# A change to a kernel

A Trainium2 kernel in raw Bass. Each change is traced through the code before it is run; then its result is given, and at the end why.

## The inputs

From the reference program:

~~~python
kernel_name = 'mk_cond_resid_d2_seqx_r2_b13ec0'
~~~

The reference program's inputs, by name, type and shape:

~~~text
x: float32 [8, 1024, 512]
cond_512: float32 [8, 256]
L0_cond_weight: float32 [512, 512]
L0_cond_bias: float32 [512]
L0_cond_affine_w: float32 [512, 256]
L0_cond_affine_b: float32 [512]
L1_cond_k_aff_w: float32 [512, 256]
L1_cond_k_aff_b: float32 [512]
L1_cond_k_w: float32 [512, 512]
L1_cond_k_b: float32 [512]
L1_cond_o_aff_w: float32 [512, 256]
L1_cond_o_aff_b: float32 [512]
L1_cond_o_w: float32 [512, 512]
L1_cond_o_b: float32 [512]
~~~

## The kernel

This version passes the check below. Parts that the changes do not touch are left out, as marked.

~~~python
from contextlib import ExitStack
import concourse.bass as bass
from concourse import mybir
F32 = mybir.dt.float32
F32R = mybir.dt.float32r
ALU = mybir.AluOpType
ACT = mybir.ActivationFunctionType
AX_X = mybir.AxisListType.X
P = 128
HEADS = 16
EPS = 1e-8
CLAMP = 256.0
DMA = 16
def build(nc, xT, condT, wT, affT, aff_b, lin_b, block_ones, token_mask, head_diag, dim_eye, outT):
    F, NT = xT.shape
    SD, B = condT.shape
    HD = F // HEADS
    KB = F // P
    SB = SD // P
    HR = P // HD
    T = 256
    N = NT // T
    PER_BATCH = NT // B // T
    R = P // HD
    TB = T // R
    TG = P // HEADS
    NG = T // TG
    QS = 8
    CT = 4
    PB = 512 // P
    NPB = QS // PB
    DEPTH = 4
    NX1 = DEPTH + 2
    FIRST_LOOP = DEPTH + 2
    NLB = 4
    GAIN = (float(SD) ** -0.5, 1.0, 1.0)
    SCALE = float(HD) ** -0.5
    WARM_STYLES, WARM_L0 = 9, 10
    L0, K, O = range(3)
    assert HR == R == CT == 4 and TG == 8 and NG == 32 and TB == 2 * CT * QS
    xT_v = xT.rearrange("(k p) t -> p k t", p=P)
    outT_v = outT.rearrange("(k p) t -> p k t", p=P)
    with ExitStack() as ctx:
        def sb(name, shape, dt=F32):
            return ctx.enter_context(nc.sbuf_tensor(name, [P] + shape, dt))
        def ps(name, shape):
            return ctx.enter_context(nc.psum_tensor(name, [P] + shape, F32))
        def sem(name):
            return ctx.enter_context(nc.semaphore(name))
        w_hi = [sb(f"w_hi{l}", [KB, F], F32R) for l in range(3)]
        w_lo = [sb(f"w_lo{l}", [KB, F], F32R) for l in range(3)]
        style = [sb(f"style{l}", [KB, B]) for l in range(3)]
        style_sq = [sb(f"style_sq{l}", [KB, HD]) for l in range(3)]
        style_t = sb("style_t", [KB, HD])
        demod = [sb(f"demod{l}", [KB, B]) for l in range(3)]
        norm = [sb(f"norm{l}", [KB, HD]) for l in range(3)]
        norm_t = sb("norm_t", [KB, HD])
        affb_sb = [sb(f"affb{l}", [KB]) for l in range(3)]
        bias_sb = [sb(f"bias{l}", [KB]) for l in range(3)]
        cond_sb = sb("cond", [SB, HD])
        eps_sb = sb("eps", [1])
        tok_mask = sb("tok_mask", [TG])
# ... lines 63 to 79 left out
        y_sb = sb("y", [HEADS, 2, TB // 2])
        yr_sb = sb("yr", [KB, T])
        y_hi, y_lo = sb("y_hi", [2, KB, T], F32R), sb("y_lo", [2, KB, T], F32R)
        o_sb = sb("o", [2, KB, T])
        k_dram = nc.dram_tensor("k_turned", (2, F, T), F32).ap()
        v_dram = nc.dram_tensor("v_turned", (2, P, TB * HEADS), F32).ap()
        y_dram = nc.dram_tensor("y_turned", (2, F, T), F32).ap()
        def halves(t, a, b, n=2):
            names = [f"d{d}" for d in range(len(t.shape) - 1)]
            flat = t.rearrange(f"p {' '.join(names)} -> p ({' '.join(names)})")
            return [flat[:, h * a * b:(h + 1) * a * b].rearrange("p (a b) -> p a b", a=a) for h in range(n)]
        aff_v = [halves(t, SB, F, 1)[0] for t in (o_sb[:, 0], y_sb[:, :, :, :], yr_sb[:, :, :])]
        w_raw = halves(p_bd[:, :, :, :], KB, F) + halves(v_sb[:, :, :, :], KB, F, 1)
        w_sq = [halves(t, KB, F, 1)[0] for t in (x1_sb[:, 1:3], kx_sb[:, :], o_sb[:, :])]
        parts = (KB, 2, 2)
        lin_ps = ps("lin_ps", [NLB, 512])
        s_ps = ps("s_ps", [2, 512])
        y_ps = ps("y_ps", [NPB, 512])
        ld_w = [[sem(f"ld_w{l}_{h}") for h in range(parts[l])] for l in range(3)]
        ld_cond, ld_small = sem("ld_cond"), sem("ld_small")
        ld_aff = [sem(f"ld_aff{l}") for l in range(3)]
        ld_x = [sem(f"ld_x{i}") for i in range(2)]
        ld_kbd = sem("ld_kbd")
        v_out_landed, v_in_landed = sem("v_out_landed"), sem("v_in_landed")
        k_out_landed, k_in_landed = sem("k_out_landed"), sem("k_in_landed")
        y_out_landed, y_in_landed = sem("y_out_landed"), sem("y_in_landed")
        st_o = [sem(f"st_o{i}") for i in range(2)]
        g_eps, g_pad, g_warm, g_zero = sem("g_eps"), sem("g_pad"), sem("g_warm"), sem("g_zero")
        v_odd = sem("v_odd")
        pe_style, v_stt, v_style = sem("pe_style"), sem("v_stt"), sem("v_style")
        v_ssq, a_wsq = sem("v_ssq"), sem("a_wsq")
        pe_norm, a_norm, v_nt, v_demod = sem("pe_norm"), sem("a_norm"), sem("v_nt"), sem("v_demod")
        a_whi, v_wlo = sem("a_whi"), sem("v_wlo")
        pe_lin, a_lin = sem("pe_lin"), sem("a_lin")
        a_xhi, v_xlo = sem("a_xhi"), sem("v_xlo")
        v_clip, v_x1 = sem("v_clip"), sem("v_x1")
        a_x1hi, v_x1lo = sem("a_x1hi"), sem("v_x1lo")
        v_krhs, v_v = sem("v_krhs"), sem("v_v")
        pe_s, a_even, v_sc = sem("pe_s"), sem("a_even"), sem("v_sc")
        v_max, v_sub, a_exp = sem("v_max"), sem("v_sub"), sem("a_exp")
        v_sum, v_rcp, v_prob, v_pt = sem("v_sum"), sem("v_rcp"), sem("v_prob"), sem("v_pt")
        v_pbd, a_pbd = sem("v_pbd"), sem("a_pbd")
        pe_pv, a_y = sem("pe_pv"), sem("a_y")
        a_yhi, v_ylo = sem("a_yhi"), sem("v_ylo")
        v_out = sem("v_out")
        def blocks(l, c, ms=range(KB)):
            return [("lin", l, c, m) for m in ms]
        def one(step, c):
            return [(step, c)]
        def split_done(l, h):
            return sum(parts[:l]) + h + 1
        last = N - 1
        def pe_steps(i):
            return blocks(L0, i) + blocks(O, i - 4) + blocks(K, i) + one("pv", i - 2) + one("scores", i - 1)
        pe_program = (
            [("warm", WARM_STYLES)] + one("styles", L0) + [("warm", WARM_L0)] + blocks(L0, 0, [0, 1]) + one("norms", L0)
            + blocks(L0, 0, [2]) + one("styles", K) + blocks(L0, 0, [3]) + blocks(L0, 1) + one("norms", K)
            + blocks(K, 0) + one("styles", O) + blocks(L0, 2) + blocks(K, 1) + one("norms", O) + blocks(L0, 3)
            + one("scores", 0)
            + blocks(K, 2) + blocks(L0, 4) + one("pv", 0) + one("scores", 1) + blocks(K, 3) + blocks(L0, 5)
            + one("pv", 1) + one("scores", 2) + blocks(O, 0) + blocks(K, 4) + one("pv", 2) + one("scores", 3)
            + blocks(O, 1) + blocks(K, 5) + one("pv", 3) + one("scores", 4))
        pe_program += [step for i in range(FIRST_LOOP, last - 1) for step in pe_steps(i)]
        pe_program += (
            blocks(L0, last - 1) + blocks(O, last - 5, [0, 1]) + blocks(K, last - 1) + blocks(L0, last)
            + one("pv", last - 3) + one("scores", last - 2) + blocks(K, last) + blocks(O, last - 5, [2, 3])
            + one("scores", last - 1) + blocks(O, last - 4, [0, 1]) + one("pv", last - 2) + blocks(O, last - 4, [2, 3])
            + blocks(O, last - 3, [0]) + one("scores", last) + one("pv", last - 1) + blocks(O, last - 3, [1, 2, 3])
            + blocks(O, last - 2, [0, 1]) + one("pv", last) + blocks(O, last - 2, [2, 3]) + blocks(O, last - 1)
            + blocks(O, last))
        block_no = {}
        for step in pe_program:
            if step[0] == "lin":
                block_no[step[1:]] = len(block_no)
        def done(l, c, m):
            return block_no[(l, c, m)] + 1
        block = ctx.enter_context(nc.Block())
        @block.sync
        def _(sp):
            def load_x(c):
                if c >= 2:
                    sp.wait_ge(v_x1, 2 * (c - 1))
                sp.dma_start(x_sb[:, c % 2], xT_v[:, :, c * T:(c + 1) * T]).then_inc(ld_x[c % 2], DMA)
            def load_affine(l):
                sp.dma_start(aff_v[l], affT[l].rearrange("(s p) f -> p s f", p=P)).then_inc(ld_aff[l], DMA)
            def load_affine_bias(l):
                sp.dma_start(affb_sb[l][:], aff_b[l]).then_inc(ld_aff[l], DMA)
            def load_weights(l, h):
                ks = slice(h * KB // parts[l], (h + 1) * KB // parts[l])
                sp.dma_start(w_raw[l][:, ks], wT[l].rearrange("(k p) f -> p k f", p=P)[:, ks]).then_inc(
                    ld_w[l][h], DMA)
            def k_to_dram(c):
                sp.wait_ge(a_lin, done(K, c, KB - 1))
                if c >= 2:
                    sp.wait_ge(k_in_landed, DMA * HR * (c - 1))
                sp.dma_start(k_dram[c % 2].rearrange("(k p) t -> p k t", p=P), kx_sb[:, c % 2]).then_inc(
                    k_out_landed, DMA)
            def k_from_dram(c):
                sp.wait_ge(k_out_landed, DMA * (c + 1))
                if c:
                    sp.wait_ge(v_krhs, c)
                for r in range(R):
                    t0 = (r % 2 * 2 + r // 2) * TB
                    sp.dma_start(k_st[HD * r:HD * (r + 1)],
                                 k_dram[c % 2].rearrange("(n d) t -> d n t", d=HD)[:, :, t0:t0 + TB]
                                 ).then_inc(k_in_landed, DMA)
            def spread_k(c):
                if c == 0:
                    sp.wait_ge(g_zero, 1)
                sp.wait_ge(v_krhs, c + 1)
                for r in range(R):
                    sp.dma_start(k_bd[HD * r:HD * (r + 1), r], k_rhs[HD * r:HD * (r + 1)]).then_inc(ld_kbd, DMA)
            def v_to_dram(c):
                sp.wait_ge(v_krhs, c + 1)
                if c >= 2:
                    sp.wait_ge(v_in_landed, DMA * CT * (c - 1))
                sp.dma_start(v_dram[c % 2], k_rhs[:, :, :].rearrange("p w n -> p (w n)")).then_inc(v_out_landed, DMA)
            def v_from_dram(c):
                sp.wait_ge(v_out_landed, DMA * (c + 1))
                if c:
                    sp.wait_ge(v_v, c)
                src = v_dram[c % 2].rearrange("(r d) (c s) -> d r c s", d=HD, c=CT)
                for ct in range(CT):
                    sp.dma_start(k_v[HD * ct:HD * (ct + 1)].rearrange("p r x n -> p r (x n)"),
                                 src[:, :, ct]).then_inc(v_in_landed, DMA)
            def y_to_dram(c):
                sp.wait_ge(a_y, 2 * (c + 1))
                if c >= 2:
                    sp.wait_ge(y_in_landed, DMA * (c - 1))
                for j in range(HR):
                    sp.dma_start(y_dram[c % 2].rearrange("(n d) t -> d n t", d=HD)[:, :, j * TB:(j + 1) * TB],
                                 y_sb[HD * j:HD * (j + 1), :, :, :].rearrange("p n l s -> p n (l s)")
                                 ).then_inc(y_out_landed, DMA)
            def y_from_dram(c):
                sp.wait_ge(y_out_landed, DMA * HR * (c + 1))
                if c:
                    sp.wait_ge(a_yhi, 2 * c)
                    sp.wait_ge(v_ylo, 2 * c)
                sp.dma_start(yr_sb[:, :, :], y_dram[c % 2].rearrange("(k p) t -> p k t", p=P)).then_inc(
                    y_in_landed, DMA)
            def store(c, h, parts):
                ks = slice(h * KB // parts, (h + 1) * KB // parts)
                sp.wait_ge(v_out, 2 * c + 2 * (h + 1) // parts)
                sp.dma_start(outT_v[:, ks, c * T:(c + 1) * T], o_sb[:, c % 2, ks]).then_inc(st_o[c % 2], DMA)
            load_affine(L0)
            sp.dma_start(cond_sb[:, :, 0:B], condT.rearrange("(s p) b -> p s b", p=P)).then_inc(ld_cond, DMA)
            load_affine_bias(L0)
            load_x(0)
            for h in range(parts[L0]):
                load_weights(L0, h)
            load_x(1)
# ... lines 231 to 233 left out
            for l in (K, O):
                load_affine(l)
                load_affine_bias(l)
                for h in range(parts[l]):
                    load_weights(l, h)
            load_x(2)
# ... lines 240 to 276 left out
            for i in range(FIRST_LOOP, last - 1):
                k_to_dram(i - 1)
                k_from_dram(i - 1)
                y_to_dram(i - 3)
                v_from_dram(i - 2)
                y_from_dram(i - 3)
                load_x(i + 2)
                spread_k(i - 1)
                v_to_dram(i - 1)
                store(i - 4, 0, 1)
            k_to_dram(last - 2)
            k_from_dram(last - 2)
            y_to_dram(last - 4)
            v_from_dram(last - 3)
            y_from_dram(last - 4)
            spread_k(last - 2)
            v_to_dram(last - 2)
            k_to_dram(last - 1)
            k_from_dram(last - 1)
            v_from_dram(last - 2)
            y_to_dram(last - 3)
            spread_k(last - 1)
            y_from_dram(last - 3)
            v_to_dram(last - 1)
            k_to_dram(last)
            k_from_dram(last)
            v_from_dram(last - 1)
            store(last - 5, 0, 1)
            spread_k(last)
            y_to_dram(last - 2)
            v_to_dram(last)
            y_from_dram(last - 2)
            v_from_dram(last)
            store(last - 4, 0, 1)
            y_to_dram(last - 1)
            y_from_dram(last - 1)
            store(last - 3, 0, 1)
            y_to_dram(last)
            y_from_dram(last)
            store(last - 2, 0, 1)
            store(last - 1, 0, 1)
            for h in range(2):
                store(last, h, 2)
            for b in range(2):
                sp.wait_ge(st_o[b], DMA * (len(range(b, N, 2)) + (b == last % 2)))
        @block.gpsimd
        def _(pool):
            pool.memset(p_turned[:, 0:TG, :], 0.0).then_inc(g_warm, 1)
            pool.memset(cond_sb[:, :, B:HD], 0.0).then_inc(g_pad, 1)
            for l in range(3):
                pool.memset(style_sq[l][:, :, B:HD], 0.0).then_inc(g_pad, 1)
            pool.memset(eps_sb[:, :], EPS).then_inc(g_eps, 1)
            pool.memset(k_bd[:, :, :, :], 0.0).then_inc(g_zero, 1)
        @block.tensor
        def _(pe):
            operands = {L0: (x_hi, x_lo), K: (x1_hi, x1_lo)}
            split = {L0: (a_xhi, v_xlo), K: (a_x1hi, v_x1lo), O: (a_yhi, v_ylo)}
            def linear(l, c, m):
# ... lines 335 to 352 left out
                mm.then_inc(pe_lin, 1)
            def warm(n):
                pe.wait_ge(g_warm, 1)
                idle = p_turned[:, 0:TG, :].rearrange("p g h -> p (g h)")
                for _ in range(n):
                    pe.matmul(s_ps[:, 0, 0:P], idle, idle, start=True, stop=True)
            def columns_turned(t, k):
                return t[:, k].rearrange("p (m j i) -> p j m i", j=4, i=HD)
            def styles(l):
                pe.wait_ge(ld_aff[l], DMA * 2)
                if l == 0:
                    pe.wait_ge(ld_cond, DMA)
                    pe.wait_ge(g_pad, 1)
                for s in range(SB):
                    for j in range(4):
                        mm = pe.matmul(y_ps[HD * j:HD * (j + 1), 0, l * P:(l + 1) * P], cond_sb[:, s, :],
                                       columns_turned(aff_v[l], s)[:, j], start=(s == 0), stop=(s == SB - 1))
                mm.then_inc(pe_style, 1)
            def norms(l):
                pe.wait_ge(v_ssq, l + 1)
                pe.wait_ge(a_wsq, l + 1)
                pe.wait_ge(g_pad, l + 2)
                for k in range(KB):
                    for j in range(4):
                        mm = pe.matmul(y_ps[HD * j:HD * (j + 1), 1, l * P:(l + 1) * P], style_sq[l][:, k, :],
                                       columns_turned(w_sq[l], k)[:, j], start=(k == 0), stop=(k == KB - 1))
                mm.then_inc(pe_norm, 1)
            def scores(c):
                pe.wait_ge(ld_kbd, DMA * R * (c + 1))
                if c:
# ... lines 383 to 391 left out
                mm.then_inc(pe_s, 1)
            def pv(c):
                pe.wait_ge(v_pbd, c + 1)
                pe.wait_ge(a_pbd, TG // 2 * (c + 1))
# ... lines 396 to 398 left out
                else:
                    pe.wait_ge(a_y, 2 * c)
                for q in range(QS):
                    for j in range(4):
# ... lines 403 to 412 left out
        def _(act):
            evacuated = []
            def evacuate(l, c, m, out):
                evacuated.append((l, c, m))
                assert done(l, c, m) == len(evacuated)
                act.wait_ge(pe_lin, done(l, c, m))
                b = c // PER_BATCH
                if c == 0 and m == 0:
                    act.wait_ge(v_demod, l + 1)
                src = lin_ps[:, block_no[(l, c, m)] % NLB, 0:T]
                if l == O:
                    src = src.rearrange("p (j l s) -> p j l s", j=4, l=2)
                act.activation(out, src, ACT.Identity, bias=bias_sb[l][:, m:m + 1],
                               scale=demod[l][:, m, b:b + 1]).then_inc(a_lin, 1)
            def hi_part(l, c, h, out, src, raised):
                b = c // PER_BATCH
                if c == 0:
                    act.wait_ge(v_style, l + 1)
                for k in range(h * KB // 2, (h + 1) * KB // 2):
                    a = act.activation(out[:, k], src[:, k], ACT.Copy, scale=style[l][:, k, b:b + 1])
                a.then_inc(raised, 1)
            def x_hi_of(c, h):
                act.wait_ge(ld_x[c % 2], DMA * (c // 2 + 1))
                if c >= 2:
                    act.wait_ge(pe_lin, done(L0, c - 1 if c > 2 else 0, KB - 1))
                hi_part(L0, c, h, y_hi[:, 1] if c == 1 else x_hi, x_sb[:, c % 2], a_xhi)
            def weights_hi(l, h):
                ks = slice(h * KB // parts[l], (h + 1) * KB // parts[l])
                act.wait_ge(ld_w[l][h], DMA)
                act.activation(w_hi[l][:, ks], w_raw[l][:, ks], ACT.Copy).then_inc(a_whi, 1)
            def weights_squared(l):
                act.activation(w_sq[l], w_raw[l], ACT.Square).then_inc(a_wsq, 1)
            def roots(l):
                act.wait_ge(pe_norm, l + 1)
                act.activation(norm[l][:].rearrange("p m b -> p (m b)"), y_ps[:, 1, l * P:(l + 1) * P], ACT.Sqrt,
                               bias=eps_sb[:, 0:1]).then_inc(a_norm, 1)
                if l == O:
                    act.preload_act_table_set("natural_log_exp_and_others")
# ... lines 451 to 460 left out
            act.wait_ge(g_eps, 1)
            roots(L0)
            act.wait_ge(ld_small, DMA * SMALL)
            def x1_hi_of(c, h):
                if c and h == 0:
                    act.wait_ge(pe_lin, done(K, c - 1, KB - 1))
                act.wait_ge(v_x1, 2 * c + h + 1)
                hi_part(K, c, h, x1_hi, x1_sb[:, c % NX1], a_x1hi)
            def y_hi_of(c, h):
                act.wait_ge(y_in_landed, DMA * (c + 1))
                if c >= 2:
                    act.wait_ge(pe_lin, done(O, c - 2, KB - 1))
                hi_part(O, c, h, y_hi[:, c % 2], yr_sb, a_yhi)
            def even_scores(c):
                if c == 0:
                    act.wait_ge(v_wlo, split_done(O, 1))
                    act.wait_ge(v_odd, 1)
                else:
                    act.wait_ge(v_pt, c)
                act.wait_ge(pe_s, c + 1)
                act.activation(sc[:], s_ps[:, :, :].rearrange("p x (g o n) -> p (x g) o n", o=2, n=HEADS)[:, :, 0],
                               ACT.Copy, scale=odd_mask[:, 0:1]).then_inc(a_even, 1)
            def evacuate_y(c, l):
                if c and l == 0:
                    act.wait_ge(y_out_landed, DMA * HR * c)
                act.wait_ge(pe_pv, c + 1)
                act.activation(y_sb[:, :, l].rearrange("p h (c q) -> p h c q", c=CT),
                               y_ps[:, :, :].rearrange("p b (q c l h) -> p l h c (b q)", c=CT, l=2, h=HEADS)[:, l],
                               ACT.Copy).then_inc(a_y, 1)
            def exponentials(c):
                act.wait_ge(v_sub, c + 1)
                act.activation(sc[:], sc[:], ACT.Exp, scale=SCALE).then_inc(a_exp, 1)
            def spread_some(c, t):
                act.wait_ge(v_pt, c + 1)
                act.wait_ge(pe_pv, c)
                act.activation(p_bd[:, :, TG // 2 + t, :], p_turned[:], ACT.Copy,
                               scale=tok_mask[:, TG // 2 + t:TG // 2 + t + 1]).then_inc(a_pbd, 1)
            def l0_out(c, m):
                if m == 0 and c >= NX1:
                    act.wait_ge(v_out, 2 * (c - NX1 + 1))
                evacuate(L0, c, m, x1_sb[:, c % NX1, m])
            def k_out(c, m):
                if m == 0 and c >= 2:
                    act.wait_ge(k_out_landed, DMA * (c - 1))
                evacuate(K, c, m, kx_sb[:, c % 2, m])
            def o_out(c, m):
                if m == 0 and c >= 2:
                    act.wait_ge(st_o[c % 2], DMA * (c // 2))
                evacuate(O, c, m, o_sb[:, c % 2, m].rearrange("p (l j s) -> p j l s", l=2, j=4))
            def act_steps(i):
                c0, c1, c2, c3, c4 = range(i, i - 5, -1)
                return [
                    (c2, even_scores), (c0, l0_out, 0), (c2, exponentials), (c0, l0_out, 1), (c0, l0_out, 2),
                    (c0, x1_hi_of, 0), (c0, l0_out, 3), (c4, o_out, 0), (c0, x1_hi_of, 1), (c2, spread_some, 0),
                    (c4, o_out, 1), (c2, spread_some, 1), (i + 1, x_hi_of, 0), (c4, o_out, 2), (c2, spread_some, 2),
                    (i + 1, x_hi_of, 1), (c4, o_out, 3), (c2, spread_some, 3), (c0, k_out, 0), (c3, y_hi_of, 0),
                    (c0, k_out, 1), (c3, y_hi_of, 1), (c0, k_out, 2), (c0, k_out, 3), (c2, evacuate_y, 0),
                    (c2, evacuate_y, 1)]
            act_head = [
# ... lines 520 to 522 left out
                (0, k_out, 1), (0, k_out, 2), (0, k_out, 3), (O, weights_hi, 0), (2, l0_out, 0), (1, x1_hi_of, 0),
                (2, l0_out, 1), (1, x1_hi_of, 1), (2, l0_out, 2), (O, weights_hi, 1), (2, l0_out, 3),
                (O, weights_squared), (3, x_hi_of, 0), (1, k_out, 0), (3, x_hi_of, 1), (1, k_out, 1), (1, k_out, 2),
                (1, k_out, 3), (O, roots), (2, x1_hi_of, 0), (2, x1_hi_of, 1), (3, l0_out, 0), (3, l0_out, 1),
                (3, l0_out, 2), (3, l0_out, 3), (4, x_hi_of, 0), (4, x_hi_of, 1),
                (0, even_scores), (2, k_out, 0), (0, exponentials), (2, k_out, 1),
                (2, k_out, 2), (2, k_out, 3), (3, x1_hi_of, 0), (3, x1_hi_of, 1), (4, l0_out, 0), (0, spread_some, 0),
                (0, spread_some, 1), (0, spread_some, 2), (0, spread_some, 3), (4, l0_out, 1), (4, l0_out, 2),
                (4, l0_out, 3), (5, x_hi_of, 0), (5, x_hi_of, 1), (0, evacuate_y, 0), (0, evacuate_y, 1),
                (1, even_scores), (3, k_out, 0), (1, exponentials), (3, k_out, 1), (3, k_out, 2), (3, k_out, 3),
                (4, x1_hi_of, 0), (4, x1_hi_of, 1), (5, l0_out, 0), (1, spread_some, 0), (1, spread_some, 1),
                (1, spread_some, 2), (1, spread_some, 3), (5, l0_out, 1), (5, l0_out, 2), (5, l0_out, 3),
                (0, y_hi_of, 0), (0, y_hi_of, 1), (1, evacuate_y, 0), (1, evacuate_y, 1), (2, even_scores),
                (0, o_out, 0), (2, exponentials), (0, o_out, 1), (0, o_out, 2), (0, o_out, 3), (6, x_hi_of, 0),
                (6, x_hi_of, 1), (4, k_out, 0), (2, spread_some, 0), (2, spread_some, 1), (2, spread_some, 2),
                (2, spread_some, 3), (4, k_out, 1), (4, k_out, 2), (4, k_out, 3), (5, x1_hi_of, 0), (5, x1_hi_of, 1),
                (2, evacuate_y, 0), (2, evacuate_y, 1), (3, even_scores), (1, y_hi_of, 0), (1, y_hi_of, 1),
                (1, o_out, 0), (3, exponentials), (1, o_out, 1), (1, o_out, 2), (1, o_out, 3), (5, k_out, 0),
                (3, spread_some, 0), (3, spread_some, 1), (3, spread_some, 2), (3, spread_some, 3), (5, k_out, 1),
                (5, k_out, 2), (5, k_out, 3), (3, evacuate_y, 0), (3, evacuate_y, 1), (2, y_hi_of, 0),
                (2, y_hi_of, 1)]
            act_tail = [
                (last - 3, even_scores), (last - 1, l0_out, 0), (last - 3, exponentials), (last - 1, l0_out, 1),
                (last - 1, l0_out, 2), (last - 1, x1_hi_of, 0), (last - 1, l0_out, 3), (last - 5, o_out, 0),
                (last - 1, x1_hi_of, 1), (last - 3, spread_some, 0), (last - 3, spread_some, 1), (last - 5, o_out, 1),
                (last - 3, spread_some, 2), (last - 3, spread_some, 3), (last, x_hi_of, 0), (last, x_hi_of, 1),
                (last - 1, k_out, 0), (last - 4, y_hi_of, 0), (last - 1, k_out, 1), (last - 4, y_hi_of, 1),
                (last - 1, k_out, 2), (last - 1, k_out, 3), (last, l0_out, 0), (last, l0_out, 1), (last, l0_out, 2),
                (last, x1_hi_of, 0), (last, l0_out, 3), (last, x1_hi_of, 1), (last - 3, evacuate_y, 0),
                (last - 3, evacuate_y, 1), (last - 2, even_scores), (last, k_out, 0), (last - 2, exponentials),
                (last, k_out, 1), (last, k_out, 2), (last, k_out, 3), (last - 5, o_out, 2), (last - 5, o_out, 3),
                (last - 3, y_hi_of, 0), (last - 3, y_hi_of, 1), (last - 2, spread_some, 0),
                (last - 2, spread_some, 1), (last - 2, spread_some, 2), (last - 2, spread_some, 3),
                (last - 1, even_scores), (last - 4, o_out, 0), (last - 4, o_out, 1), (last - 1, exponentials),
                (last - 2, evacuate_y, 0), (last - 2, evacuate_y, 1), (last - 4, o_out, 2), (last - 4, o_out, 3),
                (last - 1, spread_some, 0), (last - 1, spread_some, 1), (last - 1, spread_some, 2),
                (last - 1, spread_some, 3), (last - 3, o_out, 0), (last, even_scores), (last - 1, evacuate_y, 0),
                (last - 1, evacuate_y, 1), (last, exponentials), (last - 3, o_out, 1), (last - 3, o_out, 2),
                (last - 2, y_hi_of, 0), (last - 2, y_hi_of, 1), (last - 3, o_out, 3), (last, spread_some, 0),
                (last, spread_some, 1), (last, spread_some, 2), (last, spread_some, 3), (last - 2, o_out, 0),
                (last - 2, o_out, 1), (last, evacuate_y, 0), (last, evacuate_y, 1), (last - 1, y_hi_of, 0),
                (last - 1, y_hi_of, 1), (last - 2, o_out, 2), (last - 2, o_out, 3), (last - 1, o_out, 0),
                (last - 1, o_out, 1), (last - 1, o_out, 2), (last - 1, o_out, 3), (last, y_hi_of, 0),
                (last, y_hi_of, 1), (last, o_out, 0), (last, o_out, 1), (last, o_out, 2), (last, o_out, 3)]
            for c, step, *args in act_head + [s for i in range(FIRST_LOOP, last - 1) for s in act_steps(i)] + act_tail:
                step(c, *args)
        @block.vector
        def _(dve):
            def lo_part(l, c, h, out, src, hi, made, raised):
                b = c // PER_BATCH
                dve.wait_ge(made, 2 * c + h + 1)
                for k in range(h * KB // 2, (h + 1) * KB // 2):
                    v = dve.scalar_tensor_tensor(out=out[:, k], in0=src[:, k], scalar=style[l][:, k, b:b + 1],
                                                 in1=hi[:, k], op0=ALU.mult, op1=ALU.subtract)
                v.then_inc(raised, 1)
            def x_lo_of(c, h):
                hi, lo = (y_hi[:, 1], y_lo[:, 1]) if c == 1 else (x_hi, x_lo)
                lo_part(L0, c, h, lo, x_sb[:, c % 2], hi, a_xhi, v_xlo)
            def x1_lo_of(c, h):
                lo_part(K, c, h, x1_lo, x1_sb[:, c % NX1], x1_hi, a_x1hi, v_x1lo)
            def y_lo_of(c, h):
                lo_part(O, c, h, y_lo[:, c % 2], yr_sb, y_hi[:, c % 2], a_yhi, v_ylo)
            def style_of(l):
                dve.wait_ge(pe_style, l + 1)
                dve.transpose(style_t[:].rearrange("p m b -> p (m b)"), y_ps[:, 0, l * P:(l + 1) * P]).then_inc(v_stt, 1)
                dve.wait_ge(v_stt, l + 1)
                dve.scalar_tensor_tensor(
                    out=style[l][:], in0=style_t[:, :, 0:B], scalar=GAIN[l],
                    in1=affb_sb[l][:].unsqueeze(2).to_broadcast([P, KB, B]),
                    op0=ALU.mult, op1=ALU.add).then_inc(v_style, 1)
                dve.wait_ge(v_style, l + 1)
                dve.tensor_tensor(style_sq[l][:, :, 0:B], style[l][:], style[l][:], ALU.mult).then_inc(v_ssq, 1)
            def weights_lo(l, h):
                ks = slice(h * KB // parts[l], (h + 1) * KB // parts[l])
                dve.wait_ge(a_whi, split_done(l, h))
                dve.tensor_tensor(w_lo[l][:, ks], w_raw[l][:, ks], w_hi[l][:, ks], ALU.subtract).then_inc(v_wlo, 1)
            def demod_of(l):
                dve.wait_ge(a_norm, l + 1)
                dve.transpose(norm_t[:].rearrange("p m b -> p (m b)"),
                              norm[l][:].rearrange("p m b -> p (m b)")).then_inc(v_nt, 1)
                dve.wait_ge(v_nt, l + 1)
                dve.reciprocal(demod[l][:], norm_t[:, :, 0:B]).then_inc(v_demod, 1)
# ... lines 605 to 615 left out
            dve.tensor_reduce(out=odd_mask[:], in_=tok_mask[:].rearrange("p (a o) -> p o a", o=2), axis=AX_X,
                              op=ALU.add).then_inc(v_odd, 1)
            def turn_k(c):
                dve.wait_ge(k_in_landed, DMA * R * (c + 1))
                if c:
                    dve.wait_ge(pe_s, c)
                    dve.wait_ge(v_out_landed, DMA * c)
                dve.tensor_copy(k_rhs[:].rearrange("p (c x q) n -> p c x q n", c=CT, x=2),
                                k_st[:].rearrange("p n (x c q) -> p c x q n", x=2, c=CT)).then_inc(v_krhs, 1)
            def turn_v(c):
                if c == 0:
                    dve.wait_ge(a_wsq, 3)
                    dve.wait_ge(v_wlo, split_done(O, 1))
                dve.wait_ge(v_in_landed, DMA * CT * (c + 1))
                if c >= 2:
                    dve.wait_ge(pe_pv, c - 1)
                for hi in range(2):
                    v = dve.transpose(v_sb[:, c % 2, hi * NG // 2:(hi + 1) * NG // 2],
                                      k_v[:, 2 * hi:2 * hi + 2].rearrange("p l x n -> p x l n"))
                v.then_inc(v_v, 1)
            def make_x1(c, h):
                x1h = x1_sb[:, c % NX1, h * half:(h + 1) * half]
                dve.wait_ge(a_lin, done(L0, c, (h + 1) * half - 1))
                dve.tensor_scalar(x1h, x1h, CLAMP, -CLAMP, ALU.min, ALU.max).then_inc(v_clip, 1)
                dve.wait_ge(v_clip, 2 * c + h + 1)
                dve.tensor_tensor(x1h, x1h, x_sb[:, c % 2, h * half:(h + 1) * half], ALU.add).then_inc(v_x1, 1)
            def merge_scores(c):
                dve.wait_ge(a_even, c + 1)
                odd = s_ps[:, :, :].rearrange("p x (g o n) -> p (x g) o n", o=2, n=HEADS)[:, :, 1]
                dve.scalar_tensor_tensor(out=sc[:], in0=odd, scalar=odd_mask[:, 1:2], in1=sc[:],
                                         op0=ALU.mult, op1=ALU.add).then_inc(v_sc, 1)
            def subtract_maxima(c):
                dve.wait_ge(v_sc, c + 1)
                dve.tensor_reduce(out=mx[:], in_=sc[:], axis=AX_X, op=ALU.max).then_inc(v_max, 1)
                dve.wait_ge(v_max, c + 1)
                dve.tensor_tensor(sc[:], sc[:], mx[:].unsqueeze(2).to_broadcast([P, NG, HEADS]),
                                  ALU.subtract).then_inc(v_sub, 1)
            def finish(c, h):
                oh = o_sb[:, c % 2, h * half:(h + 1) * half]
                dve.wait_ge(a_lin, done(O, c, (h + 1) * half - 1))
                dve.tensor_tensor(oh, oh, x1_sb[:, c % NX1, h * half:(h + 1) * half], ALU.add).then_inc(v_out, 1)
            half = KB // 2
            def normalise(c):
                dve.wait_ge(a_exp, c + 1)
                dve.tensor_reduce(out=total[:], in_=sc[:], axis=AX_X, op=ALU.add).then_inc(v_sum, 1)
# ... lines 661 to 669 left out
                dve.transpose(p_turned[:].rearrange("p g h -> p (g h)"),
                              sc[:].rearrange("p g h -> p (g h)")).then_inc(v_pt, 1)
            def spread_probabilities(c):
                dve.wait_ge(v_pt, c + 1)
                dve.wait_ge(pe_pv, c)
                for t in range(TG // 2):
                    v = dve.tensor_scalar(p_bd[:, :, t, :], p_turned[:], tok_mask[:, t:t + 1], None, ALU.mult)
                v.then_inc(v_pbd, 1)
            def dve_steps(i):
                c0, c1, c2, c3, c4 = range(i, i - 5, -1)
                return [
                    (c2, merge_scores), (c2, subtract_maxima), (c0, make_x1, 0), (c2, normalise), (c0, make_x1, 1),
                    (c0, x1_lo_of, 0), (c1, turn_k), (c0, x1_lo_of, 1), (c2, spread_probabilities), (c4, finish, 0),
                    (c2, turn_v), (c4, finish, 1), (i + 1, x_lo_of, 0), (i + 1, x_lo_of, 1), (c3, y_lo_of, 0),
                    (c3, y_lo_of, 1)]
            dve_head = [
                (K, style_of), (0, make_x1, 0), (K, weights_lo, 0), (0, make_x1, 1), (0, x1_lo_of, 0),
                (K, weights_lo, 1), (0, x1_lo_of, 1), (1, make_x1, 0), (K, demod_of), (1, make_x1, 1),
                (2, x_lo_of, 0), (2, x_lo_of, 1), (O, style_of), (1, x1_lo_of, 0), (1, x1_lo_of, 1),
                (O, weights_lo, 0), (2, make_x1, 0), (O, weights_lo, 1), (2, make_x1, 1), (3, x_lo_of, 0),
                (3, x_lo_of, 1), (0, turn_k), (O, demod_of),
                (2, x1_lo_of, 0), (2, x1_lo_of, 1), (3, make_x1, 0), (3, make_x1, 1),
                (4, x_lo_of, 0), (4, x_lo_of, 1), (0, merge_scores), (0, subtract_maxima), (1, turn_k),
                (0, normalise), (0, turn_v), (3, x1_lo_of, 0), (3, x1_lo_of, 1), (0, spread_probabilities),
                (4, make_x1, 0), (4, make_x1, 1), (5, x_lo_of, 0), (5, x_lo_of, 1), (2, turn_k), (1, merge_scores),
                (1, subtract_maxima), (1, normalise), (1, turn_v), (4, x1_lo_of, 0), (4, x1_lo_of, 1),
                (1, spread_probabilities), (5, make_x1, 0), (5, make_x1, 1), (0, y_lo_of, 0), (0, y_lo_of, 1),
                (2, merge_scores), (2, subtract_maxima), (3, turn_k), (2, normalise), (0, finish, 0), (6, x_lo_of, 0),
                (6, x_lo_of, 1), (0, finish, 1), (2, spread_probabilities), (2, turn_v), (5, x1_lo_of, 0),
                (5, x1_lo_of, 1), (1, y_lo_of, 0), (1, y_lo_of, 1), (3, merge_scores), (3, subtract_maxima),
                (3, normalise), (1, finish, 0), (4, turn_k), (1, finish, 1), (3, spread_probabilities), (3, turn_v),
                (2, y_lo_of, 0), (2, y_lo_of, 1)]
            dve_tail = [
                (last - 3, merge_scores), (last - 3, subtract_maxima), (last - 1, make_x1, 0), (last - 3, normalise),
                (last - 1, make_x1, 1), (last - 1, x1_lo_of, 0), (last - 2, turn_k), (last - 1, x1_lo_of, 1),
                (last - 3, spread_probabilities), (last - 3, turn_v), (last - 5, finish, 0), (last, x_lo_of, 0),
                (last, x_lo_of, 1), (last - 4, y_lo_of, 0), (last - 4, y_lo_of, 1), (last, make_x1, 0),
                (last, make_x1, 1), (last, x1_lo_of, 0), (last, x1_lo_of, 1), (last - 2, merge_scores),
                (last - 2, subtract_maxima), (last - 1, turn_k), (last - 2, normalise), (last - 2, turn_v),
                (last - 2, spread_probabilities), (last - 5, finish, 1), (last - 1, merge_scores),
                (last - 1, subtract_maxima), (last - 3, y_lo_of, 0), (last - 3, y_lo_of, 1), (last, turn_k),
                (last - 1, turn_v), (last - 1, normalise), (last - 1, spread_probabilities), (last - 4, finish, 0),
                (last - 4, finish, 1), (last, merge_scores), (last, subtract_maxima), (last, normalise),
                (last - 2, y_lo_of, 0), (last - 2, y_lo_of, 1), (last, spread_probabilities), (last, turn_v),
                (last - 3, finish, 0), (last - 3, finish, 1), (last - 2, finish, 0), (last - 1, y_lo_of, 0),
                (last - 1, y_lo_of, 1), (last - 2, finish, 1), (last - 1, finish, 0), (last - 1, finish, 1),
                (last, y_lo_of, 0), (last, y_lo_of, 1), (last, finish, 0), (last, finish, 1)]
            for c, step, *args in dve_head + [s for i in range(FIRST_LOOP, last - 1) for s in dve_steps(i)] + dve_tail:
                step(c, *args)
SMALL = 3 + 1
_LAYERS = (("L0_cond_weight", "L0_cond_affine_w", "L0_cond_affine_b", "L0_cond_bias"),
           ("L1_cond_k_w", "L1_cond_k_aff_w", "L1_cond_k_aff_b", "L1_cond_k_b"),
           ("L1_cond_o_w", "L1_cond_o_aff_w", "L1_cond_o_aff_b", "L1_cond_o_b"))
def kernel(**inputs):
# ... lines 724 to 727 left out
    B, L, F = x.shape
# ... lines 729 to 735 left out
    HD = F // HEADS
# ... lines 737 to 741 left out
    d = {n: nc.dram_tensor(n, a.shape, mybir.dt.from_np(a.dtype), kind="ExternalInput").ap() for n, a in arrays.items()}
    outT = nc.dram_tensor("outT", (F, B * L), F32, kind="ExternalOutput").ap()
# ... lines 744 to 749 left out
~~~

## The check

Each version is built for the chip and then run in the instruction-level simulator with its race detector on. The run must end, and the outputs must be finite and agree with the reference within bounds. A version can fail by a data race, a semaphore race, a deadlock, NaN or inf, wrong values, a read of memory that it has not written, or a refusal by the build. The simulator fills memory that was never written with NaN and refuses most reads of bytes that still belong to an earlier tile. The race detector takes semaphore waits and drains, with what follows from them, as order. Queue order serves between TensorE's matmuls and transposes, except in the row-tile case below; on another engine it does not order a compute instruction's write after an earlier compute instruction's read, whatever the distance. It also counts as data races, when nothing orders them, two engines on one PSUM bank and 32-partition quadrant, reads included; two matmuls from different row tiles of one tiling mode into one bank and quadrant; and two Pool instructions in which different Q7 cores both read or both write the same 16 partitions, the cores being counted from each operand's start partition. A wait on an engine's compute instruction covers its earlier compute instructions. Most reads of SBUF or PSUM bytes last written under another tensor's name are refused, padding included.

## Change 1, to the kernel above

~~~diff
--- before.py
+++ after.py
@@ -35,6 +35,7 @@
     NLB = 4
     GAIN = (float(SD) ** -0.5, 1.0, 1.0)
     SCALE = float(HD) ** -0.5
+    WARM_END = 14
     WARM_STYLES, WARM_L0 = 9, 10
     L0, K, O = range(3)
     assert HR == R == CT == 4 and TG == 8 and NG == 32 and TB == 2 * CT * QS
@@ -103,6 +104,7 @@
         v_out_landed, v_in_landed = sem("v_out_landed"), sem("v_in_landed")
         k_out_landed, k_in_landed = sem("k_out_landed"), sem("k_in_landed")
         y_out_landed, y_in_landed = sem("y_out_landed"), sem("y_in_landed")
+        y_last_landed = [sem(f"y_last_landed{h}") for h in range(2)]
         st_o = [sem(f"st_o{i}") for i in range(2)]
         g_eps, g_pad, g_warm, g_zero = sem("g_eps"), sem("g_pad"), sem("g_warm"), sem("g_zero")
         v_odd = sem("v_odd")
@@ -143,9 +145,9 @@
         pe_program += (
             blocks(L0, last - 1) + blocks(O, last - 5, [0, 1]) + blocks(K, last - 1) + blocks(L0, last)
             + one("pv", last - 3) + one("scores", last - 2) + blocks(K, last) + blocks(O, last - 5, [2, 3])
-            + one("scores", last - 1) + blocks(O, last - 4, [0, 1]) + one("pv", last - 2) + blocks(O, last - 4, [2, 3])
-            + blocks(O, last - 3, [0]) + one("scores", last) + one("pv", last - 1) + blocks(O, last - 3, [1, 2, 3])
-            + blocks(O, last - 2, [0, 1]) + one("pv", last) + blocks(O, last - 2, [2, 3]) + blocks(O, last - 1)
+            + one("scores", last - 1) + one("pv", last - 2) + blocks(O, last - 4) + blocks(O, last - 3, [0, 1])
+            + one("scores", last) + one("pv", last - 1) + blocks(O, last - 3, [2, 3]) + blocks(O, last - 2, [0, 1, 2])
+            + one("pv", last) + blocks(O, last - 2, [3]) + blocks(O, last - 1) + [("warm", WARM_END)]
             + blocks(O, last))
         block_no = {}
         for step in pe_program:
@@ -202,21 +204,23 @@
                 for ct in range(CT):
                     sp.dma_start(k_v[HD * ct:HD * (ct + 1)].rearrange("p r x n -> p r (x n)"),
                                  src[:, :, ct]).then_inc(v_in_landed, DMA)
-            def y_to_dram(c):
+            def y_to_dram(c, js=range(HR)):
                 sp.wait_ge(a_y, 2 * (c + 1))
                 if c >= 2:
                     sp.wait_ge(y_in_landed, DMA * (c - 1))
-                for j in range(HR):
+                for j in js:
                     sp.dma_start(y_dram[c % 2].rearrange("(n d) t -> d n t", d=HD)[:, :, j * TB:(j + 1) * TB],
                                  y_sb[HD * j:HD * (j + 1), :, :, :].rearrange("p n l s -> p n (l s)")
                                  ).then_inc(y_out_landed, DMA)
-            def y_from_dram(c):
+            def y_from_dram(c, parts=1):
                 sp.wait_ge(y_out_landed, DMA * HR * (c + 1))
                 if c:
                     sp.wait_ge(a_yhi, 2 * c)
                     sp.wait_ge(v_ylo, 2 * c)
-                sp.dma_start(yr_sb[:, :, :], y_dram[c % 2].rearrange("(k p) t -> p k t", p=P)).then_inc(
-                    y_in_landed, DMA)
+                for h in range(parts):
+                    ks = slice(h * KB // parts, (h + 1) * KB // parts)
+                    sp.dma_start(yr_sb[:, ks], y_dram[c % 2].rearrange("(k p) t -> p k t", p=P)[:, ks]).then_inc(
+                        y_last_landed[h] if parts > 1 else y_in_landed, DMA)
             def store(c, h, parts):
                 ks = slice(h * KB // parts, (h + 1) * KB // parts)
                 sp.wait_ge(v_out, 2 * c + 2 * (h + 1) // parts)
@@ -297,22 +301,20 @@
             y_to_dram(last - 3)
             spread_k(last - 1)
             y_from_dram(last - 3)
+            k_to_dram(last)
             v_to_dram(last - 1)
-            k_to_dram(last)
             k_from_dram(last)
             v_from_dram(last - 1)
+            spread_k(last)
+            y_from_dram(last - 2)
+            v_to_dram(last)
             store(last - 5, 0, 1)
-            spread_k(last)
-            y_to_dram(last - 2)
-            v_to_dram(last)
-            y_from_dram(last - 2)
             v_from_dram(last)
             store(last - 4, 0, 1)
-            y_to_dram(last - 1)
             y_from_dram(last - 1)
+            y_to_dram(last, range(HR // 2))
             store(last - 3, 0, 1)
-            y_to_dram(last)
-            y_from_dram(last)
+            y_from_dram(last, 2)
             store(last - 2, 0, 1)
             store(last - 1, 0, 1)
             for h in range(2):
@@ -467,7 +469,10 @@
                 act.wait_ge(v_x1, 2 * c + h + 1)
                 hi_part(K, c, h, x1_hi, x1_sb[:, c % NX1], a_x1hi)
             def y_hi_of(c, h):
-                act.wait_ge(y_in_landed, DMA * (c + 1))
+                if c == last:
+                    act.wait_ge(y_last_landed[h], DMA)
+                else:
+                    act.wait_ge(y_in_landed, DMA * (c + 1))
                 if c >= 2:
                     act.wait_ge(pe_lin, done(O, c - 2, KB - 1))
                 hi_part(O, c, h, y_hi[:, c % 2], yr_sb, a_yhi)
@@ -487,6 +492,13 @@
                 act.activation(y_sb[:, :, l].rearrange("p h (c q) -> p h c q", c=CT),
                                y_ps[:, :, :].rearrange("p b (q c l h) -> p l h c (b q)", c=CT, l=2, h=HEADS)[:, l],
                                ACT.Copy).then_inc(a_y, 1)
+            def results_to_dram(c):
+                act.wait_ge(a_y, 2 * (c + 1))
+                act.wait_ge(y_in_landed, DMA * (c - 1))
+                for j in range(HR // 2 if c == last else 0, HR):
+                    act.dma_start(y_dram[c % 2].rearrange("(n d) t -> d n t", d=HD)[:, :, j * TB:(j + 1) * TB],
+                                  y_sb[HD * j:HD * (j + 1), :, :, :].rearrange("p n l s -> p n (l s)")
+                                  ).then_inc(y_out_landed, DMA)
             def exponentials(c):
                 act.wait_ge(v_sub, c + 1)
                 act.activation(sc[:], sc[:], ACT.Exp, scale=SCALE).then_inc(a_exp, 1)
@@ -550,20 +562,21 @@
                 (last - 1, k_out, 2), (last - 1, k_out, 3), (last, l0_out, 0), (last, l0_out, 1), (last, l0_out, 2),
                 (last, x1_hi_of, 0), (last, l0_out, 3), (last, x1_hi_of, 1), (last - 3, evacuate_y, 0),
                 (last - 3, evacuate_y, 1), (last - 2, even_scores), (last, k_out, 0), (last - 2, exponentials),
-                (last, k_out, 1), (last, k_out, 2), (last, k_out, 3), (last - 5, o_out, 2), (last - 5, o_out, 3),
-                (last - 3, y_hi_of, 0), (last - 3, y_hi_of, 1), (last - 2, spread_some, 0),
-                (last - 2, spread_some, 1), (last - 2, spread_some, 2), (last - 2, spread_some, 3),
-                (last - 1, even_scores), (last - 4, o_out, 0), (last - 4, o_out, 1), (last - 1, exponentials),
-                (last - 2, evacuate_y, 0), (last - 2, evacuate_y, 1), (last - 4, o_out, 2), (last - 4, o_out, 3),
-                (last - 1, spread_some, 0), (last - 1, spread_some, 1), (last - 1, spread_some, 2),
-                (last - 1, spread_some, 3), (last - 3, o_out, 0), (last, even_scores), (last - 1, evacuate_y, 0),
-                (last - 1, evacuate_y, 1), (last, exponentials), (last - 3, o_out, 1), (last - 3, o_out, 2),
-                (last - 2, y_hi_of, 0), (last - 2, y_hi_of, 1), (last - 3, o_out, 3), (last, spread_some, 0),
-                (last, spread_some, 1), (last, spread_some, 2), (last, spread_some, 3), (last - 2, o_out, 0),
-                (last - 2, o_out, 1), (last, evacuate_y, 0), (last, evacuate_y, 1), (last - 1, y_hi_of, 0),
-                (last - 1, y_hi_of, 1), (last - 2, o_out, 2), (last - 2, o_out, 3), (last - 1, o_out, 0),
-                (last - 1, o_out, 1), (last - 1, o_out, 2), (last - 1, o_out, 3), (last, y_hi_of, 0),
-                (last, y_hi_of, 1), (last, o_out, 0), (last, o_out, 1), (last, o_out, 2), (last, o_out, 3)]
+                (last, k_out, 1), (last, k_out, 2), (last, k_out, 3), (last - 2, spread_some, 0),
+                (last - 2, spread_some, 1), (last - 5, o_out, 2), (last - 2, spread_some, 2),
+                (last - 2, spread_some, 3), (last - 5, o_out, 3), (last - 3, y_hi_of, 0), (last - 3, y_hi_of, 1),
+                (last - 1, even_scores), (last - 2, evacuate_y, 0), (last - 2, evacuate_y, 1),
+                (last - 2, results_to_dram), (last - 1, exponentials), (last - 4, o_out, 0), (last - 4, o_out, 1),
+                (last - 4, o_out, 2), (last - 4, o_out, 3), (last - 1, spread_some, 0), (last - 1, spread_some, 1),
+                (last - 3, o_out, 0), (last - 1, spread_some, 2), (last - 1, spread_some, 3), (last - 3, o_out, 1),
+                (last, even_scores), (last - 2, y_hi_of, 0), (last - 2, y_hi_of, 1), (last - 1, evacuate_y, 0),
+                (last - 1, evacuate_y, 1), (last - 1, results_to_dram), (last, exponentials), (last - 3, o_out, 2),
+                (last - 3, o_out, 3), (last - 2, o_out, 0), (last, spread_some, 0), (last, spread_some, 1),
+                (last, spread_some, 2), (last, spread_some, 3), (last - 2, o_out, 1), (last - 2, o_out, 2),
+                (last, evacuate_y, 0), (last, evacuate_y, 1), (last, results_to_dram), (last - 1, y_hi_of, 0),
+                (last - 1, y_hi_of, 1), (last - 2, o_out, 3), (last - 1, o_out, 0), (last - 1, o_out, 1),
+                (last - 1, o_out, 2), (last - 1, o_out, 3), (last, y_hi_of, 0), (last, y_hi_of, 1), (last, o_out, 0),
+                (last, o_out, 1), (last, o_out, 2), (last, o_out, 3)]
             for c, step, *args in act_head + [s for i in range(FIRST_LOOP, last - 1) for s in act_steps(i)] + act_tail:
                 step(c, *args)
         @block.vector
@@ -700,17 +713,17 @@
                 (3, normalise), (1, finish, 0), (4, turn_k), (1, finish, 1), (3, spread_probabilities), (3, turn_v),
                 (2, y_lo_of, 0), (2, y_lo_of, 1)]
             dve_tail = [
-                (last - 3, merge_scores), (last - 3, subtract_maxima), (last - 1, make_x1, 0), (last - 3, normalise),
-                (last - 1, make_x1, 1), (last - 1, x1_lo_of, 0), (last - 2, turn_k), (last - 1, x1_lo_of, 1),
+                (last - 3, merge_scores), (last - 1, make_x1, 0), (last - 3, subtract_maxima), (last - 1, make_x1, 1),
+                (last - 1, x1_lo_of, 0), (last - 3, normalise), (last - 1, x1_lo_of, 1), (last - 2, turn_k),
                 (last - 3, spread_probabilities), (last - 3, turn_v), (last - 5, finish, 0), (last, x_lo_of, 0),
                 (last, x_lo_of, 1), (last - 4, y_lo_of, 0), (last - 4, y_lo_of, 1), (last, make_x1, 0),
-                (last, make_x1, 1), (last, x1_lo_of, 0), (last, x1_lo_of, 1), (last - 2, merge_scores),
-                (last - 2, subtract_maxima), (last - 1, turn_k), (last - 2, normalise), (last - 2, turn_v),
-                (last - 2, spread_probabilities), (last - 5, finish, 1), (last - 1, merge_scores),
-                (last - 1, subtract_maxima), (last - 3, y_lo_of, 0), (last - 3, y_lo_of, 1), (last, turn_k),
-                (last - 1, turn_v), (last - 1, normalise), (last - 1, spread_probabilities), (last - 4, finish, 0),
-                (last - 4, finish, 1), (last, merge_scores), (last, subtract_maxima), (last, normalise),
-                (last - 2, y_lo_of, 0), (last - 2, y_lo_of, 1), (last, spread_probabilities), (last, turn_v),
+                (last, make_x1, 1), (last, x1_lo_of, 0), (last, x1_lo_of, 1), (last - 1, turn_k),
+                (last - 2, merge_scores), (last - 2, subtract_maxima), (last - 2, normalise), (last - 2, turn_v),
+                (last - 2, spread_probabilities), (last - 5, finish, 1), (last - 3, y_lo_of, 0),
+                (last - 3, y_lo_of, 1), (last - 1, merge_scores), (last - 1, subtract_maxima), (last, turn_k),
+                (last - 1, normalise), (last - 1, spread_probabilities), (last - 1, turn_v), (last - 4, finish, 0),
+                (last - 4, finish, 1), (last - 2, y_lo_of, 0), (last, merge_scores), (last, subtract_maxima),
+                (last - 2, y_lo_of, 1), (last, normalise), (last, spread_probabilities), (last, turn_v),
                 (last - 3, finish, 0), (last - 3, finish, 1), (last - 2, finish, 0), (last - 1, y_lo_of, 0),
                 (last - 1, y_lo_of, 1), (last - 2, finish, 1), (last - 1, finish, 0), (last - 1, finish, 1),
                 (last, y_lo_of, 0), (last, y_lo_of, 1), (last, finish, 0), (last, finish, 1)]
~~~

### Trace

1. The diff, hunk by hunk.
 - `WARM_END = 14`: a constant.
 - `y_last_landed`: two new semaphores.
 - `pe_program` tail: `pv` and `scores` move among the O blocks; `("warm", WARM_END)` goes before `blocks(O, last)`. Touches `s_ps` bank 0, `p_turned`, and the places of `pv` and `scores` among the `lin_ps` blocks.
 - `y_to_dram(c, js)`: a subset of the four j transfers. `y_from_dram(c, parts)`: `yr_sb` in one or two loads.
 - SP tail: `k_to_dram(last)` before `v_to_dram(last - 1)`; `y_to_dram` of last - 2 and last - 1 removed; for last only j = 0, 1 remain; `y_from_dram(last, 2)`.
 - `y_hi_of`: for the last chunk it waits on `y_last_landed[h]`.
 - `results_to_dram`: ACT issues `y_sb` to `y_dram`, raising `y_out_landed`.
 - `act_tail`: reordered from the line with `(last, k_out, 1)` onward; the lines before it are unchanged.
 - `dve_tail`: reordered from its first line.

2. Sizes. Blocks list m = 0..3 and `parts = (KB, 2, 2)`; `blocks(L0, 0, [0, 1])`, `[2]`, `[3]` cover one chunk, so KB = 4 and `half = KB // 2` = 2. Two semaphores join roughly seventy, and the Trainium skill's overview gives 256 per core. No tensor grows.

3. Does ACT still evacuate in PE order, as `assert done(l, c, m) == len(evacuated)` demands? PE linear order in the new tail: L0(last-1) 0-3, O(last-5) 0-1, K(last-1) 0-3, L0(last) 0-3, K(last) 0-3, O(last-5) 2-3, O(last-4) 0-3, O(last-3) 0-3, O(last-2) 0-3, O(last-1), O(last). The ACT list, stripped to `l0_out`, `k_out` and `o_out`, gives the same sequence: the new part has O(last-5) 2, 3, then last-4 0-3, last-3 0, 1, 2, 3, last-2 0, 1, 2, 3. The assert holds. Warm steps get no block number because `if step[0] == "lin"` filters them.

4. Can the end warm collide with readers of `s_ps` or the writer of `p_turned`? Before it on PE is `pv(last)`, with `pe.wait_ge(v_pbd, c + 1)`. `spread_probabilities(last)` follows `normalise(last)` and `merge_scores(last)` on DVE, and the merge waited `a_even` = last + 1. Both readers of `s_ps`, and the last write of `p_turned`, precede the warm matmuls. Its operand form is that of the opening warms. Closed by the `v_pbd` wait.

5. The y traffic split over SP and ACT: can a `y_out_landed` wait be met by the next chunk's increments? `results_to_dram(last - 1)` follows `evacuate_y(last - 1, 0)`, which waits `y_out_landed` >= 64 * (last - 1), all of chunks 0 to last - 2. `evacuate_y(last, 0)` likewise waits 64 * last, and both halves of chunk last wait `a_y` at 2 * (last + 1). So one chunk's increments are complete before the next chunk's begin. The ACT DMA reads `y_sb` after `act.wait_ge(a_y, 2 * (c + 1))`, so the activations have landed rather than merely been issued. Closed.

6. Reuse of `y_dram` and `yr_sb`. `results_to_dram(c)` waits `y_in_landed` >= 16 * (c - 1), so chunk c - 2 has been read back. `y_from_dram(last, 2)` waits `a_yhi` and `v_ylo` at 2 * last before overwriting `yr_sb`. Half h fills k slices 2h and 2h + 1, which are exactly those `hi_part` reads after `y_last_landed[h]` reaches 16. The lo part follows through `a_yhi`. Closed.

7. Issue order in the tails. The DVE list now begins `(last - 3, merge_scores), (last - 1, make_x1, 0), (last - 3, subtract_maxima), (last - 1, make_x1, 1)`. Before, `subtract_maxima` came ahead of `make_x1`. Question: does ACT give `make_x1(last - 1, 0)` what it needs without needing `subtract_maxima(last - 3)` first?

8. The ACT list at that point is untouched: `(last - 3, even_scores), (last - 1, l0_out, 0), (last - 3, exponentials), (last - 1, l0_out, 1)`.
 - `even_scores(last - 3)` needs `v_pt` >= last - 3, from the loop's final trip (i = last - 2 normalises chunk last - 4), and `pe_s` >= last - 2, from `scores(last - 3)` in that trip. It runs and raises `a_even` to last - 2.
 - `l0_out(last - 1, 0)` needs its PE block and `v_out` >= 2 * (last - 6). The loop finished chunk last - 6. It raises `a_lin` to done(L0, last-1, 0); call this D.
 - `exponentials(last - 3)` has `act.wait_ge(v_sub, c + 1)`, that is `v_sub` >= last - 2.

9. DVE meanwhile: `merge_scores(last - 3)` passes on `a_even`. Then `make_x1(last - 1, 0)` has `dve.wait_ge(a_lin, done(L0, c, (h + 1) * half - 1))`, with h = 0 and half = 2: done(L0, last-1, 1) = D + 1, since blocks 0 and 1 are consecutive in `blocks(L0, last - 1)`. `a_lin` is raised by one in each `evacuate`, and by nothing else printed; the only thing that raises it to D + 1 is `l0_out(last - 1, 1)`.

10. Closing the circle. ACT cannot reach `l0_out(last - 1, 1)` before `exponentials(last - 3)` gets `v_sub` = last - 2. Only `subtract_maxima(last - 3)` raises `v_sub` to that value, and it stands on DVE behind `make_x1(last - 1, 0)`, which waits for `a_lin` = D + 1. The Trainium skill's PSUM page says ScalarE and VectorE queues are strict FIFO, so neither engine can step past its wait.

11. Could another increment release either side? `v_sub` has its single `.then_inc(v_sub, 1)` in `subtract_maxima`, at one per chunk; chunks 0 to last - 4 give last - 3, one short. `a_lin` stands at D because every earlier block is counted exactly once by the assert. In the old DVE list `subtract_maxima(last - 3)` preceded `make_x1`, so `exponentials` got its value and `l0_out 1` followed; the count is therefore not off by one. The loop's own order, `(c2, subtract_maxima), (c0, make_x1, 0)`, also agrees with ACT's.

12. Remaining places, briefly. Later in the DVE tail, `make_x1(last, 0)` comes before `merge_scores(last - 2)`, while ACT issues all of `l0_out(last)` before `exponentials(last - 2)`, so no second knot of this kind appears there. `linear`, `scores`, `pv` and the rest of `normalise` are partly left out; nothing in the knot of steps 8 to 10 depends on their hidden lines, since both stuck waits and all their sources are printed.

13. Weighing. The y split and the warm matmuls are covered by their waits, and the build's evacuation assert holds. The cycle ACT `exponentials(last - 3)` → DVE `subtract_maxima(last - 3)` behind `make_x1(last - 1, 0)` → ACT `l0_out(last - 1, 1)` occurs on every schedule, at the start of the tail and before any of the new y transfers run. The forecast is a deadlock.

Verdict before the run: it deadlocks (chance of passing: 2 in 100).

### Result

The version deadlocked.

~~~text
DeadlockException: Deadlock detected!
simulate(): machine quiescent with 43 timeline(s) still parked — deadlock:
  core 0 I-11087: parked on SemWait { wait: SyncWait { sync_type: semaphore, id: 156, ant_name: Some("v_sub"), wait_mode: sem_ge_imm, wait_value: Some(29), wait_reg: None }, receive_overhead_ns: 8 }
  core 0 I-1133: parked on SemWait { wait: SyncWait { sync_type: semaphore, id: 150, ant_name: Some("v_krhs"), wait_mode: sem_ge_imm, wait_value: Some(30), wait_reg: None }, receive_overhead_ns: 0 }
  core 0 I-13101: parked on SemWait { wait: SyncWait { sync_type: semaphore, id: 143, ant_name: Some("a_lin"), wait_mode: sem_ge_imm, wait_value: Some(346), wait_reg: None }, receive_overhead_ns: 7 }
[cut]
~~~

## Trying a fix

Steps 8 to 10 found it: with last = 31, `v_sub` 29 is the wait of `exponentials(28)`, and `a_lin` 346 is D + 1. `v_krhs` 30 is `spread_k(29)`, stuck downstream behind `turn_k(29)`; the message is cut. `subtract_maxima(last - 3)` must precede `make_x1(last - 1, 0)`.

~~~diff
--- before.py
+++ after.py
@@ -714,5 +714,5 @@
                 (2, y_lo_of, 0), (2, y_lo_of, 1)]
             dve_tail = [
-                (last - 3, merge_scores), (last - 1, make_x1, 0), (last - 3, subtract_maxima), (last - 1, make_x1, 1),
+                (last - 3, merge_scores), (last - 3, subtract_maxima), (last - 1, make_x1, 0), (last - 1, make_x1, 1),
                 (last - 1, x1_lo_of, 0), (last - 3, normalise), (last - 1, x1_lo_of, 1), (last - 2, turn_k),
                 (last - 3, spread_probabilities), (last - 3, turn_v), (last - 5, finish, 0), (last, x_lo_of, 0),
~~~

`v_sub` 29 now comes before DVE waits for `a_lin` 346, so ACT can pass `exponentials(28)` and evacuate the next block. `normalise(28)` stays after `x1_lo_of(30, 0)`; ACT supplies that half before `spread_some(28, 0)` needs `v_pt`, so no new circle forms. The later printed tails order without a knot. The remaining risk is a race in the y transfers, hidden until now, or a wait in a left-out line; both look small. Chance of passing: 91 in 100.

The patched version passed the check.

The run confirms that one swapped pair in `dve_tail` ends the deadlock, and the rest of the change runs with it; the patched version was not run on a chip. It cures the fault without an added wait, and gives up only `make_x1(last - 1, 0)` ahead of the maxima. "must precede" is too strong: moving `(last - 1, l0_out, 1)` ahead of `(last - 3, exponentials)` in `act_tail` would also break the circle.

## Why change 1 failed

Two in-order queues stop for good when each stands at a wait whose raiser is queued behind the other's wait. The rule comes from the code's waits and from the Trainium skill's PSUM page, which makes both queues strict FIFO. Before the change the same ACT order was safe, because `subtract_maxima(last - 3)` preceded `make_x1(last - 1, 0)` on DVE. A chip would hang too (not run).

The trace in hindsight. Steps 8 to 10 decided it: they name both waits and the two instructions queued behind them. Step 12 sets aside the partly left-out functions, rightly, since both stuck waits are printed. The pass bears out in the simulator the points closed in steps 3 to 6 and the later tail order of step 12, because those lines are unchanged in the patched version.

To carry over. When one engine's hand-written step list is reordered, walk it beside the other engine's unchanged list, and check at every wait that its raiser is not queued behind a step that needs something still behind this wait.
